# A change to a kernel

A Trainium2 kernel in raw Bass. Each change is traced through the code before it is run; then its result is given, and at the end why.

## The inputs

From the reference program:

~~~python
kernel_name = 'mk_gnn_ffn_d2_gnn_r16_cf9c41'
~~~

The reference program's inputs, by name, type and shape:

~~~text
x: float32 [625, 768]
src: int32 [10000]
dst: int32 [10000]
edge_type_34: int32 [10000]
L0_gnn_W1: float32 [768, 768]
L0_gnn_a_src1: float32 [8, 96]
L0_gnn_a_dst1: float32 [8, 96]
L0_gnn_b1: float32 [768]
L0_gnn_W2: float32 [768, 768]
L0_gnn_a_src2: float32 [1, 768]
L0_gnn_a_dst2: float32 [1, 768]
L0_gnn_b2: float32 [768]
L0_ffn_v_w: float32 [768]
L0_ffn_v_b: float32 []
L0_ffn_gate_w: float32 [768, 8]
L0_ffn_gate_b: float32 [8]
L0_ffn_w1: float32 [8, 768, 192]
L0_ffn_b1: float32 [8, 192]
L0_ffn_w2: float32 [8, 192, 768]
L0_ffn_b2: float32 [8, 768]
L0_ffn_out_w: float32 [2, 768]
L0_ffn_out_b: float32 [768]
L0_ffn_bk_scale: float32 [768]
L1_gnn_W_rel: float32 [34, 768, 768]
L1_gnn_W_root: float32 [768, 768]
L1_gnn_b_rgcn: float32 [768]
L1_gnn_W_gcn: float32 [768, 768]
L1_gnn_b_gcn: float32 [768]
L1_ffn_Wr: float32 [768, 8]
L1_ffn_w1: float32 [8, 768, 192]
L1_ffn_w3: float32 [8, 768, 192]
L1_ffn_w2: float32 [8, 192, 768]
L1_ffn_s1: float32 [768, 192]
L1_ffn_s3: float32 [768, 192]
L1_ffn_s2: float32 [192, 768]
~~~

## The kernel

This version passes the check below. Parts that the changes do not touch are left out, as marked.

~~~python
import concourse.bass as bass
from concourse import mybir
from contextlib import ExitStack, contextmanager
N, D = 625, 768
P = 125
T = N // P
K = D // 128
EDGES = 10000
EP = 125
ET = EDGES // EP
REL = 34
HEADS, HC = 8, D // 8
NE, F = 8, 192
FF = NE * F
FK = FF // 128
CAP = 196
# ... lines 17 to 20 left out
RT = 2
# ... lines 22 to 24 left out
FEW = 4
# ... lines 26 to 42 left out
MANY = -(-EDGES * MORE // ((RT + MORE - 1) * 128 + 1))
HALF = D // 2
BANK = 512
EPS = 1e-5
STAGES = [
    ("rows", [0, 0, 0, 1]), ("turn1", [0, 0, 3, 3]), ("relations_of", [1, 0, 0, 0]), ("ranks", [0, 1, 0, 0]),
    ("w1", [0, 0, 3, 2]), ("mask", [3, 2, 0, 0]), ("heads1", [HEADS - 1, HEADS, HEADS, HEADS]),
    ("last_sums", [0, 2, 0, 2]), ("turn_w2", [3, 3, 2, 2]), ("heads2", [3, 2, 1, 3]),
    ("turn3", [0, 3, 2, 0]), ("route1", [0, 0, 1, 3]), ("lists", [0, 0, 2, 0]), ("inner1", [6, 6, 0, 0]),
# ... lines 52 to 58 stand in the diff
RING = 3
# ... lines 60 to 65 stand in the diff
    return i * (2 * per) + (b * per + more)
TURN_W2 = [("turn", 0)] + [job for t in range(1, T) for job in (("turn", t), ("product", t - 1))] + [("product", T - 1)]
XT_TURNED = [0, K, K + T, K + 2 * T, K + 3 * T, 2 * K + 3 * T]
BEFORE, _n = {}, [0, 0, 0, 0]
for _name, _jobs in STAGES:
    BEFORE[_name] = list(_n)
# ... lines 72 to 75 left out
TW = P + P % 2
# ... lines 77 to 110 left out
    def sync(self):
        self.eng.wait_ge(self.own, self.n if self.extra is None else self.n + self.extra)
    def but(self, last):
        self.eng.wait_ge(self.own, self.n - last if self.extra is None else self.n - last + self.extra)
    def do(self, ins):
        self(ins)
        self.sync()
# ... lines 118 to 126 left out
def build(nc, x, src, dst, etype, w):
    f32, f32r, bf16 = mybir.dt.float32, mybir.dt.float32r, mybir.dt.bfloat16
    i32, u32, i16 = mybir.dt.int32, mybir.dt.uint32, mybir.dt.int16
    ALU, ACT, AX = mybir.AluOpType, mybir.ActivationFunctionType, mybir.AxisListType
    out = w["out"]
    z_dram = nc.dram_tensor("z_dram", [FIRST + MANY * 128, D], f32).ap()
# ... lines 133 to 139 stand in the diff
    mat_dram = nc.dram_tensor("mat_dram", [BC, 16], f32).ap()
    rho_dram = nc.dram_tensor("rho_dram", [BC, 4], f32).ap()
    green_dram = nc.dram_tensor("green_dram", [2, N], f32).ap()
    ctx = ExitStack()
    with ctx:
        def sb(name, shape, dt=f32, where=ctx):
            return where.enter_context(nc.sbuf_tensor(name, shape, dt))
        def sem(name):
            return ctx.enter_context(nc.semaphore(name))
        x_res = sb("x_res", [P, T, D])
        with ExitStack() as under:
            xn_all = sb("xn", [128, T, D], f32, under)
        xT_lo = sb("xT_lo", [128, T, K, 128], f32r)
# ... lines 153 to 160 left out
        xT_hi = sb("xT_hi", [128, T, K, TW], f32r)
# ... lines 162 to 165 left out
        ident = sb("ident", [128, 128])
# ... lines 167 to 173 left out
        comb1 = sb("comb1", [P, T, NE])
# ... lines 175 to 206 left out
        def slot(q):
            return PS[:, q * 2 * BANK:(q + 1) * 2 * BANK]
        full = [sem(f"slot{q}_full") for q in range(4)]
# ... lines 210 to 240 left out
        whole_ready, z_begun, z_filled = sem("whole_ready"), sem("z_begun"), sem("z_filled")
        ld_shared, ld_w13, ld_w2e = sem("ld_shared"), [sem(f"ld_w13_{b}") for b in range(RING)], [sem(f"ld_w2_{b}") for b in range(RING)]
        inlist2_ready, rows2_ready = sem("inlist2_ready"), sem("rows2_ready")
# ... lines 244 to 249 stand in the diff
        m_gathered, m_stored, m_split_lo = sem("m_gathered"), sem("m_stored"), sem("m_split_lo")
        m_loaded = [sem("m_loaded0"), sem("m_loaded1")]
        act_more, dve_more, pe_more = sem("act_more"), sem("dve_more"), sem("pe_more")
# ... lines 253 to 290 left out
                before = sb("before", [P, P], f32, edges)
# ... lines 292 to 303 left out
        with g:
# ... lines 305 to 312 left out
            S = sb("S", [BC, BC + 2, 8], f32, g)
# ... lines 314 to 329 left out
            w1_parts = [[sb(f"w1_{part}_{b}", [128, K, 128], f32r, g) for part in ("hi", "lo")] for b in range(SETS)]
            gate_parts = [sb(f"gate_{part}", [128, K, NE + 1], f32r, g) for part in ("hi", "lo")]
# ... lines 332 to 357 left out
        with late:
# ... lines 359 to 364 left out
            pre = sb("pre", [128, SHARED + OWN13 + 2 * OWN2], f32, late)
# ... lines 366 to 369 left out
            w13 = [pre[:, SHARED:SHARED + OWN13].rearrange("p (k f) -> p k f", k=K)]
            s2, w2e_0 = (pre[0:rows, SHARED + OWN13 + n * OWN2:SHARED + OWN13 + (n + 1) * OWN2].rearrange("p (c d) -> p c d", c=2)
                         for n, rows in enumerate((HC, 128)))
# ... lines 373 to 398 left out
            w13 += [wroot[:, :, :].rearrange("p k d -> p (k d)")[:, b * K * 2 * F:(b + 1) * K * 2 * F].rearrange("p (k f) -> p k f", k=K)
                    for b in range(2)]
            fx = [sb(f"fx{b}", [128, D], f32, g) for b in range(4)]
            fxT = [sb(f"fxT{b}", [128, K, CAP], f32, g) for b in range(2)]
            gate = [tail[:, b * 2 * CAP:(b + 1) * 2 * CAP].rearrange("p (c n) -> p c n", c=2) for b in range(2)]
            hidden = [sb(f"hidden{b}", [128, 2, CAP], f32, g) for b in range(2)]
# ... lines 405 to 408 left out
            inlist2 = [sb(f"inlist2_{b}", [P, T, RT * 128], bf16, g) for b in range(4)]
# ... lines 410 to 414 left out
            ysel = sb("ysel", [P, T, NE], f32, g)
            yrow = sb("yrow", [128, 2, T], u32, g)
            yw_all = sb("yw", [128, 2, T], f32, g)
# ... lines 418 to 426 stand in the diff
            low, high = ((0, REL - 1), (RT, RT + MORE - 1))[what]
            return eng.value_load(more_at[0:1, what, first:MANY][:, bass.ds(m, 1)], min_val=low, max_val=high)
        def number_of(eng, number, most):
# ... lines 430 to 441 left out
        psT = lambda q: slot(q)[:, 0:T * 128].rearrange("p (t c) -> p t c", c=128)
# ... lines 443 to 456 left out
        def _(sp):
# ... lines 458 to 460 left out
            sp.dma_start(x_res[:, :, :], x.rearrange("(t p) d -> p t d", p=P)).then_inc(ld_x, 16)
# ... lines 462 to 482 left out
            with sp.If(total > FEW):
                for n in range(FEW, MANY, FEW):
                    rows = min(FEW, MANY - n) * 128
                    sp.dma_start(z_dram[FIRST + n * 128:FIRST + n * 128 + rows, :], x[0:rows, :]).then_inc(z_begun, 16)
# ... lines 487 to 584 left out
            def load_w13(e, b, signal):
                for first, n, of in ((0, 0, slice(0, F)), (F, 1, slice(128, F)), (256, 1, slice(0, 128))):
                    sp.dma_start(w13[b][:, :, first:first + of.stop - of.start], v13[n][e, :, :, of]).then_inc(signal, 16)
# ... lines 588 to 601 left out
            for e in range(RING, NE):
                sp.wait_ge(inner_full, SH + 3 * (e - RING + 1))
                load_w13(e, e % RING, ld_w13[e % RING])
                sp.wait_ge(outer_full, SH + RT * (e - RING + 1))
                load_w2e(e, e % RING)
            for t in range(T):
                sp.wait_ge(tile_done, t + 1)
                for first, end in ((0, EVEN), (EVEN, P)):
                    sp.dma_start(out[t * P + first:t * P + end, :], x_res[first:end, t, :]).then_inc(out_stored, 16)
            sp.wait_ge(out_stored, 32 * T)
        @block.gpsimd
        def _(pool):
# ... lines 614 to 650 left out
            step(pool.tensor_tensor(ga, ga, in_group, ALU.subtract))
# ... lines 652 to 657 left out
            step(pool.tensor_tensor(rec[:, :, 2], dstf[:, :], gb[:, 0, :], ALU.subtract))
# ... lines 659 to 671 left out
            with step.turns(ET // AHEAD, 3) as j:
                step.do(pool.tensor_copy(idxb[:, :, :], cidx[:, :, bass.ds(j * AHEAD, AHEAD)]))
                pool.sem_inc(begun, 1)
                for n in range(AHEAD):
                    pool.indirect_dma_start(evwb[:, n:n + 1], None, inv_dram,
                                            bass.IndirectOffsetOnAxis(ap=idxb[:, 0, n:n + 1], axis=0)).then_inc(evw_loaded, 16)
                    pool.indirect_dma_start(zidxb[:, n:n + 1], None, zrow_dram,
# ... lines 679 to 687 left out
            def scatter_records(first, n):
# ... lines 689 to 691 left out
                for k in range(n):
                    pool.indirect_dma_start(edge_dram, bass.IndirectOffsetOnAxis(ap=idxb2[:, k:k + 1], axis=0), recb[:, k, :], None,
# ... lines 694 to 700 left out
            def gather_x(b, k, tiles=RT):
                pool.wait_ge(rows_ready, 2 * k + b + 1)
                pool.sem_inc(begun, 1)
                for j in range(tiles):
                    pool.indirect_dma_start(xg[b][j][:, :], None, xn_dram,
# ... lines 706 to 720 left out
            def further_gather(m):
                pool.wait_ge(dve_more, m * 11 + 8)
                pool.sem_inc(begun, 1)
                pool.indirect_dma_start(xg[0][0][:, :], None, xn_dram,
# ... lines 725 to 728 left out
            def gather_z(z_rows):
                pool.wait_ge(layer_done, 3)
                with pool.Fori(0, ET // 4) as j:
                    for b in range(4):
                        pool.wait_ge(idx_used, j * 4 + b + 1)
                        pool.sem_inc(begun, 1)
                        pool.indirect_dma_start(zg[b][0:EP, :], None, z_rows,
                                                bass.IndirectOffsetOnAxis(ap=zib[b][:, :], axis=0)).then_inc(gathered[b], 16)
            def gather_groups(z_rows):
                pool.wait_ge(layer_done, 3)
                for q in range(T * GT):
                    if q >= ZRING:
                        pool.wait_ge(msg_ready, q - ZRING + 1)
                    pool.indirect_dma_start(zrows[q % ZRING], None, z_rows,
                                            bass.IndirectOffsetOnAxis(ap=grow[:, q:q + 1], axis=0)).then_inc(gathered[q % ZRING], 16)
            for gather, rows in ((gather_z, "all"), (gather_groups, "fit")):
                with (pool.If(largest > GE) if rows == "all" else pool.Else()):
                    if rows == "fit":
# ... lines 747 to 757 left out
            for e in range(NE):
                pool.wait_ge(rows2_ready, e + 1)
                for j in range(RT):
                    k = e * RT + j
                    if k >= 4:
                        pool.wait_ge(turned, k - 3)
                    b = k % 4
                    pool.indirect_dma_start(fx[b][0:HT, :], None, xn_dram,
# ... lines 766 to 777 stand in the diff
        @block.scalar
        def _(act):
            step = Track(act, act_step)
            def evict(stage, q, k, dst_ap, src_ap, signal=None):
                act.wait_ge(full[q], BEFORE[stage][q] + k + 1)
                ins = act.activation(dst_ap, src_ap, ACT.Copy)
# ... lines 784 to 791 left out
            def sides(q):
                return slot(q).rearrange("p (b c) -> p b c", c=BANK)[0:P, :, 0:HALF]
            def unpack_high(n):
                act.wait_ge(onehots_used, ROUND[n + 1])
                step(act.activation(limb[n][:, :, :], packed(n)[:, :, REL:PK], ACT.Copy, bias=UNPACK_BIAS, scale=1.0 / PACK))
                step.do(act.activation(rel_high[n][:, :], packed_relations(n), ACT.Copy, bias=UNPACK_BIAS, scale=1.0 / PACK))
# ... lines 798 to 801 left out
            for k in range(K):
                q = 2 + k % 2
                evict("turn1", q, k // 2, xT[:, k, :].rearrange("p (t c) -> p t c", c=P), psT(q)[:, :, 0:P], xT_ready)
# ... lines 805 to 815 left out
            def exps1(b, h):
                if not isinstance(h, int) or h >= 2:
                    act.wait_ge(full[3], h + BEFORE["heads1"][3])
                for t in range(T):
                    for q, to, bias in ((1, e1[b], al[:, t, 0, bass.ds(h, 1)]), (2, e2[b], al_low[:, t, bass.ds(h, 1)])):
                        if t == 0:
                            act.wait_ge(full[q], h + BEFORE["heads1"][q] + 1)
                        ins = act.activation(to[:, t, :].rearrange("p (t c) -> p t c", c=P), psT(q)[0:P, :, 0:P],
# ... lines 824 to 830 left out
            def exps2(g):
# ... lines 832 to 834 left out
                for t in range(T):
                    for side, to, bias in ((0, e1[0], al[:, t, 0, 0:1]), (1, e2[0], al_low[:, t, 0:1])):
                        of = slot(q)[0:P, side * BANK:side * BANK + (i1 - i0) * 128].rearrange("p (i c) -> p i c", c=128)
                        step(act.activation(to[:, t, i0 * P:i1 * P].rearrange("p (i c) -> p i c", c=P), of[:, :, 0:P],
# ... lines 839 to 842 left out
            def head_scaled(b, h):
                act.wait_ge(sums_ready, h + 1)
                o = slot(3)[0:P, b * BANK:b * BANK + T * (HC + 1)].rearrange("p (t c) -> p t c", c=HC + 1)
                for t in range(T):
                    step(act.activation(xn[:, t, bass.ds(h * HC, HC)], o[:, t, 0:HC], ACT.Copy, scale=smax[:, 3 + b, t:t + 1]))
# ... lines 848 to 872 left out
            def w1_high(to, raw_part):
                step.do(act.activation(to, raw_part, ACT.Copy))
# ... lines 875 to 1003 left out
            def further_tile(m):
                mine = Track(act, act_more)
                mine.extra = m * 4
                for half in range(2):
                    act.wait_ge(m_loaded[half], m * 16 + 16)
                    mine.do(act.activation(whi[0][:, half * KH:(half + 1) * KH, :],
                                           raw[:, half * KH:(half + 1) * KH, :], ACT.Copy))
                act.wait_ge(pe_more, m * 3 + 2)
                mine.do(act.activation(xhi[0][0][:, :, :], columns_of(0), ACT.Copy))
                act.wait_ge(pe_more, m * 3 + 3)
                act.wait_ge(m_stored, m * 16 + 16)
                mine.do(act.activation(zb[0][0].rearrange("p (b c) -> p b c", b=2),
                                       slot(2).rearrange("p (b c) -> p b c", c=BANK)[:, :, 0:HALF], ACT.Copy))
# ... lines 1017 to 1024 left out
            def high(i, b, z):
                act.wait_ge(gathered[z], i * 16 + 16)
                act.wait_ge(hot_ready, i * 4 + z + 1)
                step.do(act.activation(mhi[b][0:EP, :], zg[z][0:EP, :], ACT.Copy, scale=gtmp[:, z:z + 1]))
                act.sem_inc(msg_hi, 1)
            def tile_high(n):
                q, k = MSG_SLOT[n]
                act.wait_ge(full[q], BEFORE["messages"][q] + k + 1)
                act.activation(h1_hi[:, n, :].rearrange("p (b c) -> p b c", b=2), sides(q), ACT.Copy, scale=dinv[:, n:n + 1]).then_inc(msg_hi, 1)
# ... lines 1034 to 1038 left out
            with act.Else():
                act.wait_ge(graph_ready, 1)
                for q in range(T * GT):
# ... lines 1042 to 1044 left out
                    act.activation(mhi[q % 4][:, :], zrows[q % ZRING], ACT.Copy, scale=grec[:, q, 1:2]).then_inc(msg_hi, 1)
                    if q in WHOLE_AT:
                        t = WHOLE_AT.index(q)
                        act.activation(cnt_whole[:, t, 0:HALF_N + HALF_MM], counts[:, t, 0:HALF_N + HALF_MM], ACT.Copy).then_inc(whole_ready, 1)
# ... lines 1049 to 1056 left out
            for k in range(0, K, 2):
                act.activation(gcn_hi[:, k:k + 2, :], wgcn[:, k:k + 2, :], ACT.Copy).then_inc(split_hi, 1)
            for k, (q, n) in enumerate(GCN_SUM):
                act.wait_ge(full[q], BEFORE["gcn_sum"][q] + n + 1)
                act.activation(in_halves(sum_hi, k), halves_of(q), ACT.Copy).then_inc(xT_ready, 1)
            for t, (q, n) in enumerate(TURN6):
                root(var_ready, STD_BEFORE[4] + t + 1, rstd[:, t:t + 1], t5[:, 0, t:t + 1])
                evict("turn6", q, n, xT[:, :, t * P:(t + 1) * P], columns2(q)[:, :, 0:P], xT_ready)
            def take_x(n, j):
                act.wait_ge(turned, n * RT + j + 1)
                step.do(act.activation(fxT[n % 2][:, :, j * HT:(j + 1) * HT], columns2(0)[:, :, 0:HT], ACT.Copy))
                act.sem_inc(x_taken, 1)
            def y_out(n, j):
                act.wait_ge(outer_full, SH + n * RT + j + 1)
                if n > 0:
                    act.wait_ge(y_stored[j], 16 * n)
                step.do(act.activation(yb[j][0:HT, :].rearrange("p (b c) -> p b c", b=2),
                                       slot(2)[0:HT, :].rearrange("p (b c) -> p b c", c=BANK)[:, :, 0:HALF], ACT.Copy))
# ... lines 1075 to 1080 stand in the diff
                act.sem_inc(srow_ready, 1)
            def expert_gates(n):
                act.wait_ge(inner_full, SH + 3 * n + 1)
                step.do(act.activation(gate[n % 2][0:F - 128, 1, :], slot(1)[0:F - 128, 0:CAP], ACT.Silu))
                act.sem_inc(gate_ready, 1)
                act.wait_ge(inner_full, SH + 3 * n + 2)
                step.do(act.activation(gate[n % 2][:, 0, :], slot(1)[:, BANK:BANK + CAP], ACT.Silu))
# ... lines 1088 to 1092 left out
            def shared_turned(t):
                act.wait_ge(h_turned, t + 1)
                if t >= 2:
                    act.wait_ge(outer_full, t - 1)
                step.do(act.activation(hhT[t % 2][:, :, 0:P], slot(3)[0:HC, BANK + 256:2 * BANK].rearrange("p (c n) -> p c n", c=2)[:, :, 0:P], ACT.Copy))
# ... lines 1098 to 1111 left out
            for j in range(RT):
                take_x(0, j)
            for n in range(NE):
                expert_gates(n)
                if n < 2:
                    if n == 1:
                        score_row(4)
                    for j in range(RT):
                        y_out(n, j)
                        take_x(n + 1, j)
                    score_row(3 if n == 0 else n + SPREAD_AHEAD)
# ... lines 1123 to 1133 stand in the diff
            step = Track(dve, dve_step)
            do = step.do
            def tt(o, a, b, op):
                return dve.tensor_tensor(o, a, b, op)
# ... lines 1138 to 1141 left out
            def norm_steps(n, source):
                for t in range(T):
                    for s in range(2):
                        step(dve.bn_stats(stats[:, t, s, :], source[:, t, s * HALF:(s + 1) * HALF]))
# ... lines 1146 to 1155 left out
                for t in range(T):
                    do(ts(xn[:, t, :], source[:, t, :], mv[:, t, 0:1], rstd[:, t:t + 1], ALU.subtract, ALU.mult))
                    dve.sem_inc(xn_ready, 1)
                    yield
            def norm_tile(n, source, t):
                for s in range(2):
                    step(dve.bn_stats(stats[:, t, s, :], source[:, t, s * HALF:(s + 1) * HALF]))
# ... lines 1163 to 1168 left out
                do(ts(xn[:, t, :], source[:, t, :], mv[:, t, 0:1], rstd[:, t:t + 1], ALU.subtract, ALU.mult))
# ... lines 1170 to 1229 left out
            first_norm = norm_steps(1, x_res)
            for j in range(ET):
# ... lines 1232 to 1237 left out
                if j == ET - 2 * K + AHEAD - 1:
                    dve.wait_ge(full[3], BEFORE["rows"][3] + 1)
# ... lines 1240 to 1320 left out
            def rows(q, b, n=RT):
# ... lines 1322 to 1356 left out
            def shift_steps(b, h):
# ... lines 1358 to 1365 left out
                dve.scalar_tensor_tensor(rcol[b][:, :, 1], target, 0.2, smax[:, 2, :], ALU.mult, ALU.subtract).then_inc(r_ready, 1)
# ... lines 1367 to 1431 left out
            of, tile_n = smore[:, :, :], iota16[0:1, 0:MANY]
# ... lines 1433 to 1726 left out
            for c in range(PARTED):
                dve.wait_ge(xhi_ready, c + 1)
                tt(h_low[:, c, PARTED_FROM * P:N], hT[:, c, PARTED_FROM * P:N], h_high[:, c, :].bitcast(f32),
                   ALU.subtract).then_inc(xlo_ready, 1)
                dve.wait_ge(split_hi, FK + 2 + c)
                dve.wait_ge(used, c + 1)
                tt(w2_low[:, c, :], fw2[:, c, :], w2_high[c].bitcast(f32), ALU.subtract).then_inc(split_lo, 1)
# ... lines 1734 to 1739 left out
            for t in range(T):
                q = t % 4
                dve.wait_ge(full[q], BEFORE["outer1"][q] + t // 4 + 1)
                xr = x_res[:, t, :].rearrange("p (b c) -> p b c", b=2)
# ... lines 1744 to 1874 left out
            with dve.Else():
                last_step, step.n = step.n, first_step
                def h1_out(n):
                    q, k = MSG_SLOT[n]
                    dve.wait_ge(msg_hi, T * GT + T if n == T - 1 else (n + 1) * GT + TILE_AT + 1 + n + 1)
                    do(dve.scalar_tensor_tensor(h1_lo[:, n, :].rearrange("p (b c) -> p b c", b=2),
                                                slot(q).rearrange("p (b c) -> p b c", c=BANK)[0:P, :, 0:HALF], dinv[:, n:n + 1],
                                                h1_hi[:, n, :].bitcast(f32).rearrange("p (b c) -> p b c", b=2), ALU.mult, ALU.subtract))
                    free_slot(q)
                    dve.sem_inc(h1_ready, 1)
                for q in range(T * GT):
# ... lines 1886 to 1889 left out
                    dve.scalar_tensor_tensor(mlo[q % 4][:, :], zrows[q % ZRING], grec[:, q, 1:2], mhi[q % 4][:, :].bitcast(f32),
                                             ALU.mult, ALU.subtract).then_inc(msg_ready, 1)
# ... lines 1892 to 1897 left out
            for k in range(0, K, 2):
                dve.wait_ge(split_hi, 2 * REL + SPLITS1 + k // 2 + 1)
                tt(gcn_lo[:, k:k + 2, :], wgcn[:, k:k + 2, :], gcn_hi[:, k:k + 2, :].bitcast(f32), ALU.subtract).then_inc(split_lo, 1)
            for k, (q, n) in enumerate(GCN_SUM):
                dve.wait_ge(xT_ready, XT_TURNED[4] + k + 1)
                do(tt(in_halves(sum_lo, k), halves_of(q), in_halves(sum_hi, k).bitcast(f32), ALU.subtract))
                free_slot(q)
                dve.sem_inc(xlo_ready, 1)
            for t, (q, n) in enumerate(GCN_W):
                dve.wait_ge(full[q], BEFORE["gcn_w"][q] + n + 1)
                xr = x_res[:, t, :].rearrange("p (b c) -> p b c", b=2)
                do(dve.scalar_tensor_tensor(xr, slot(q).rearrange("p (b c) -> p b c", c=BANK)[0:P, :, 0:HALF],
                                            dinv[:, t:t + 1], xr, ALU.mult, ALU.add))
                free_slot(q)
                do(tt(x_res[:, t, :], x_res[:, t, :], gbrow[:, :], ALU.add))
                if t == T - 1:
                    dve.sem_inc(layer_done, 1)
                norm_tile(4, x_res, t)
# ... lines 1916 to 1923 left out
            dve.wait_ge(full[3], BEFORE["slot3"][3] + 1)
            do(dve.tensor_copy(small[:, 2, LOGITS_WITH:T, :], slot(3)[0:P, 0:(T - LOGITS_WITH) * NE].rearrange("p (t e) -> p t e", e=NE)))
            route(2, None, False)
            score, lower, higher = small[:, 7, :, :], small[:, 4, :, :], small[:, 6, :, :]
            above, level, tied, place_row = (small[:, i, :, :] for i in (8, 9, 10, 11))
            do(dve.scalar_tensor_tensor(score, asg[:, :, :], -1.0, comb1[:, :, :], ALU.add, ALU.add))
# ... lines 1930 to 1933 left out
            def add_shared(t):
                dve.wait_ge(outer_full, t + 1)
                xr = x_res[:, t, :].rearrange("p (b c) -> p b c", b=2)
                do(tt(xr, slot(SHARED_SLOT[t]).rearrange("p (b c) -> p b c", c=BANK)[0:P, :, 0:HALF], xr, ALU.add))
                dve.sem_inc(outer_taken, 1)
            def rank(e, first, end):
                row = srow[e % 2]
                if first == 0:
                    dve.wait_ge(srow_ready, e + 1)
# ... lines 1943 to 1949 left out
            def placed(e):
# ... lines 1951 to 1953 left out
                do(dve.scalar_tensor_tensor(chosen, above[:, :, e], float(CAP), asg[:, :, e], ALU.is_lt, ALU.mult))
# ... lines 1955 to 1958 left out
                for t in range(T):
                    step(dve.tensor_scalar(inlist2[e % 4][:, t, 0:CAP], iota16[:, 0:CAP], poscol[:, t:t + 1], None, ALU.is_equal))
                step.sync()
                dve.sem_inc(inlist2_ready, 1)
            def rows2(e):
                dve.wait_ge(places_full, e + 1)
                L = slot(0)[0:HT, PLACES:PLACES + 2 * RT].rearrange("p (j c) -> p j c", c=2)
                do(dve.tensor_copy(node[0:HT, :], L[:, :, 0]))
                do(dve.scalar_tensor_tensor(xrow2[0:HT, e, :], L[:, :, 1], 128.0, node[0:HT, :], ALU.mult, ALU.add))
                dve.sem_inc(rows2_ready, 1)
            def hidden_rest(n):
                dve.wait_ge(gate_ready, SH + 2 * n + 1)
                do(tt(hidden[n % 2][0:F - 128, 1, :], gate[n % 2][0:F - 128, 1, :], slot(1)[F - 128:128, 0:CAP], ALU.mult))
            def hidden_first(n):
                dve.wait_ge(gate_ready, SH + 2 * n + 2)
# ... lines 1974 to 1984 stand in the diff
                for c, hot in enumerate((lower, higher)):
                    do(tt(ysel[:, :, :], yrow_f[:, :, :], hot, ALU.mult))
                    do(dve.tensor_reduce(yw[:, c, :], ysel[:, :, :], AX.X, ALU.add))
                do(dve.tensor_copy(yrow[:, :, :], yw_all[:, :, :]))
                dve.sem_inc(yrow_ready, 1)
                do(ts(above, above, float(CAP), None, ALU.is_lt))
                do(tt(comb1[:, :, :], comb1[:, :, :], above, ALU.mult))
                for c, hot in enumerate((lower, higher)):
                    do(tt(ysel[:, :, :], comb1[:, :, :], hot, ALU.mult))
                    do(dve.tensor_reduce(yw[:, c, :], ysel[:, :, :], AX.X, ALU.add))
# ... lines 1995 to 2022 left out
            rank(3, 3, T)
            placed(3)
            rank(4, 0, 3)
# ... lines 2026 to 2032 stand in the diff
                    rank(n + 3, 0, 3)
                if n + 2 < NE:
                    rows2(n + 2)
                if n + 3 < NE:
                    rank(n + 3, 3, T)
# ... lines 2038 to 2051 stand in the diff
                n = k + BEFORE[stage][q]
                if not isinstance(n, int) or n > 0:
                    pe.wait_ge(free[q], n)
            def piece(o, c0, n):
# ... lines 2056 to 2080 left out
            for j in range(ROUND[2], ET):
                count_chunk(j, 2)
                k = j - (ET - 2 * K)
                if k == 0:
                    pe.wait_ge(region_free, 2)
                    pe.wait_ge(groups_ready, 1)
                    take("rows", 3, 0)
# ... lines 2088 to 2090 left out
                if k >= 0 and k % 2 == 0:
                    k //= 2
                    take("turn1", 2 + k % 2, k // 2)
                    for t in range(T):
                        mm = pe.transpose(psT(2 + k % 2)[:, t, 0:P], xn[:, t, k * 128:(k + 1) * 128], ident[0:P, 0:P])
                    mm.then_inc(full[2 + k % 2], 1)
            def spread(q, column):
                for t in range(T):
                    mm = pe.transpose(psT(q)[0:P, t, 0:P], column(t).broadcast_to([P, P]), ident[0:P, 0:P])
                mm.then_inc(full[q], 1)
            def relations_of_targets():
# ... lines 2102 to 2104 left out
                for t in range(T):
                    mm = pe.transpose(slot(0)[0:P, t * REL:(t + 1) * REL], relc[:, t * P:(t + 1) * P], ident[0:REL, 0:REL])
# ... lines 2107 to 2120 left out
            for t, (q, n) in enumerate(W1_SLOT):
                take("w1", q, n)
                for k in range(K):
                    for side in range(2):
                        mm = pe.matmul(slot(q)[0:P, side * BANK:side * BANK + HALF], xT[:, k, t * P:(t + 1) * P],
                                       gw[0][:, k, side * HALF:(side + 1) * HALF], start=(k == 0), stop=(k == K - 1))
# ... lines 2127 to 2131 left out
                for i in MASKS_WITH.get(t, ()):
                    q, n = MASK_SLOT[i]
                    take("mask", q, n)
                    for m in range(T):
                        mm = pe.transpose(psT(q)[0:P, m, 0:P], cnt[:, m, i * P:(i + 1) * P], ident[0:P, 0:P])
# ... lines 2137 to 2161 left out
            for t in range(T):
                pe.wait_ge(cols_ready, t + 1)
                for h, q in ((0, 3), (1, 0)):
                    mm = pe.transpose(psT(q)[0:P, t, 0:P], al[:, t, 0, h:h + 1].broadcast_to([P, P]), ident[0:P, 0:P])
# ... lines 2166 to 2285 left out
            pe.transpose(slot(2)[:, 0:FK], b1r, ident[0:FK, 0:FK]).then_inc(full[2], 1)
# ... lines 2287 to 2481 left out
            with pe.Else():
                pe.wait_ge(ld_root, 48)
                for n in range(T):
                    for q in range(n * GT, (n + 1) * GT):
                        pe.wait_ge(msg_ready, q + 1)
                        for high, part in ((True, mhi[q % 4]), (False, mlo[q % 4])):
                            for s in range(2):
                                mm = pe.matmul(slot(MSG_SLOT[n][0])[0:P, s * BANK:s * BANK + HALF], hotf[q % 4][:, 0:P],
                                               part[:, s * HALF:(s + 1) * HALF],
# ... lines 2491 to 2501 left out
                for k in range(3):
                    take_sum(k)
                    for t in range(T - 1):
                        for rows in (h1_hi, h1_lo):
                            neighbours(k, t, rows, cnt_whole, rows is h1_hi and t == 0, False)
# ... lines 2507 to 2512 left out
                for k in range(3, K):
                    take_sum(k)
                    for t in range(T):
                        for rows in (h1_hi, h1_lo):
                            mm = neighbours(k, t, rows, cnt_whole, rows is h1_hi and t == 0, rows is h1_lo and t == T - 1)
                    mm.then_inc(full[GCN_SUM[k][0]], 1)
            def gcn_weight(t):
                q, n = GCN_W[t]
                take("gcn_w", q, n)
                for k in range(K):
# ... lines 2523 to 2525 left out
                    for n, (sums, weight) in enumerate(((sum_hi, gcn_hi), (sum_hi, gcn_lo), (sum_lo, gcn_hi))):
                        for side in range(2):
                            mm = pe.matmul(slot(q)[0:P, side * BANK:side * BANK + HALF], sums[:, k, t * P:(t + 1) * P],
                                           weight[:, k, side * HALF:(side + 1) * HALF], start=(k == 0 and n == 0), stop=(k == K - 1 and n == 2))
                mm.then_inc(full[q], 1)
            def shared_inner(t):
                pe.wait_ge(xT_ready, XT_TURNED[5] + t + 1)
                pe.wait_ge(free[t // 2], BEFORE["slot3"][t // 2])
# ... lines 2534 to 2538 left out
            def last_logits():
                pe.wait_ge(free[3], BEFORE["slot3"][3])
# ... lines 2541 to 2549 left out
            for t in range(1, T):
                gcn_weight(t)
                turn_tile("turn6", 5, t - 1, *TURN6[t - 1])
            pe.wait_ge(ld_shared, 64)
            shared_inner(0)
            turn_tile("turn6", 5, T - 1, *TURN6[T - 1])
# ... lines 2556 to 2558 left out
            def shared_turn(t):
# ... lines 2560 to 2562 left out
                for c in range(2):
                    o = BANK + 256 + c * 128
                    mm = pe.transpose(slot(3)[0:HC, o:o + P], shh[:, t, c * HC:(c + 1) * HC], ident[0:P, 0:P])
                mm.then_inc(h_turned, 1)
            def shared_outer(t, q):
                pe.wait_ge(hT_ready, t + 1)
                pe.wait_ge(h2_ready, min(2 * q + 2, T))
                if t >= 3:
                    pe.wait_ge(outer_taken, t - 1)
                for c in range(2):
                    for s in range(2):
                        mm = pe.matmul(slot(q)[0:P, s * BANK:s * BANK + HALF], hhT[t % 2][:, c, 0:P], s2[:, c, s * HALF:(s + 1) * HALF],
                                       start=(c == 0), stop=(c == 1))
                mm.then_inc(outer_full, 1)
            def score_spread(e):
                pe.wait_ge(scol_ready, e + 1)
                pe.wait_ge(srow_ready, e)
                spread(3, lambda t: scol[e % 2][:, t:t + 1])
            def list_places(e):
                pe.wait_ge(inlist2_ready, e + 1)
                for j in range(RT):
                    c = PLACES + 2 * j
                    for t in range(T):
# ... lines 2586 to 2591 stand in the diff
                if k:
                    pe.wait_ge(x_taken, k)
                for c in range(K):
                    mm = pe.transpose(slot(0)[:, c * 128:c * 128 + HT], fx[k % 4][0:HT, c * 128:(c + 1) * 128], ident[0:HT, 0:HT])
                mm.then_inc(turned, 1)
            def inner_product(e, between=lambda: None):
                weights = w13[e % RING]
                pe.wait_ge(ld_w13[e % RING], 48 * (e // RING + 1))
                pe.wait_ge(x_taken, RT * (e + 1))
                pe.wait_ge(h2_ready, SH + e)
                pe.wait_ge(outer_taken, SH - 1)
                for part, n, q, bank in INNER:
                    if part == "up":
                        between()
                        pe.wait_ge(outer_taken, SH + RT * e)
                    for k in range(K):
# ... lines 2608 to 2620 stand in the diff
            shared_inner(3)
            shared_turn(1)
            shared_inner(4)
            pe.wait_ge(hT_ready, 2)
# ... lines 2625 to 2627 left out
            pe.wait_ge(srow_ready, 1)
# ... lines 2629 to 2635 left out
            pe.wait_ge(outer_taken, 1)
            list_places(0)
            pe.wait_ge(srow_ready, 2)
# ... lines 2639 to 2648 left out
            for j in range(RT):
                outer_product(0, j)
# ... lines 2651 to 2653 left out
            for j in range(RT):
                outer_product(1, j)
# ... lines 2656 to 2659 left out
            for e in range(2, NE):
# ... lines 2661 to 2663 left out
                outer_product(e, 0)
                if e + 1 < NE:
                    turn_x(e + 1, 1)
                if e + SPREAD_AHEAD < NE:
                    score_spread(e + SPREAD_AHEAD)
# ... lines 2669 to 2675 stand in the diff
    "L0_gnn_a_dst1",
    "L0_gnn_b1",
    "L0_gnn_W2",
    "L0_gnn_a_src2",
# ... lines 2680 to 2705 left out
def kernel(**inputs):
# ... lines 2707 to 2711 left out
    for name in ["x", "src", "dst", "edge_type_34"] + _WEIGHTS:
# ... lines 2713 to 2716 left out
        aps[name] = nc.dram_tensor(f"in_{name}", a.shape, mybir.dt.from_np(a.dtype), kind="ExternalInput").ap()
    aps["out"] = nc.dram_tensor("out_0", (N, D), mybir.dt.float32, kind="ExternalOutput").ap()
# ... lines 2719 to 2721 left out
~~~

## The check

Each version is built for the chip and then run in the instruction-level simulator with its race detector on. The run must end, and the outputs must be finite and agree with the reference within bounds. A version can fail by a data race, a semaphore race, a deadlock, NaN or inf, wrong values, a read of memory that it has not written, or a refusal by the build. The simulator fills memory that was never written with NaN and refuses most reads of bytes that still belong to an earlier tile.

## Change 1, to the kernel above

~~~diff
--- before.py
+++ after.py
@@ -52,7 +52,7 @@
     ("outer1", [2, 1, 1, 1]),
     ("turn4", [0, 2, 2, 1]), ("relations", [REL + EXTRA, REL, REL + EXTRA, REL]),
     ("messages", [1, 2, 1, 1]), ("gcn_sum", [1, 2, 2, 1]), ("gcn_w", [0, 0, 2, 3]),
-    ("turn6", [2, 2, 1, 0]), ("slot3", [0, 0, 0, 1 + NE]),
+    ("turn6", [2, 2, 1, 0]), ("slot3", [0, 0, 0, 1 + NE + RT]),
 ]
 SH = T
 HT = CAP // 2
@@ -60,6 +60,8 @@
 SPREAD_AHEAD = 4
 LOGITS_WITH = 3
 PLACES = 768
+FINAL = NE - 1
+JOINED_SLOT = (1, 3, 2, 0, 1)
 assert CAP % 2 == 0 and 2 * CAP <= BANK
 INNER = (("both", 1, 1, 0), ("gate", 0, 1, 1), ("up", 2, 2, 0))
 def at(i, b, per, more=0):
@@ -133,7 +135,7 @@
     inv_dram = nc.dram_tensor("inv_dram", [REL * N, 1], f32).ap()
     zrow_dram = nc.dram_tensor("zrow_dram", [REL * N, 1], u32).ap()
     xn_dram = nc.dram_tensor("xn_dram", [T * 128, D], f32).ap()
-    y_dram = nc.dram_tensor("y_dram", [NE * CAP, D], f32).ap()
+    y_dram = nc.dram_tensor("y_dram", [FINAL * CAP, D], f32).ap()
     edge_dram = nc.dram_tensor("edge_dram", [T * GE, 4], f32).ap()
     v_dram = nc.dram_tensor("v_dram", [N], f32).ap()
     comb_dram = nc.dram_tensor("comb_dram", [NE, N], f32).ap()
@@ -244,6 +246,7 @@
         turned, x_taken, inner_full, gate_ready, h2_ready = sem("turned"), sem("x_taken"), sem("inner_full"), sem("gate_ready"), sem("h2_ready")
         h_turned, hT_ready, outer_full, outer_taken = sem("h_turned"), sem("hT_ready"), sem("outer_full"), sem("outer_taken")
         places_full = sem("places_full")
+        hots_ready, y_hi, y_lo, joined = sem("hots_ready"), sem("y_hi"), sem("y_lo"), sem("joined")
         y_stored, scol_ready, srow_ready, yrow_ready = [sem("y_stored0"), sem("y_stored1")], sem("scol_ready"), sem("srow_ready"), sem("yrow_ready")
         tile_done = sem("tile_done")
         y_lower_gathered, y_gathered = sem("y_lower_gathered"), [sem(f"y_gathered{t}") for t in range(1, T)]
@@ -418,9 +421,13 @@
             yw = yw_all[0:P, :, :]
             picked = sb("picked", [P, 2, T], f32, g)
             xrow2 = sb("xrow2", [128, NE, RT], u32, g)
+            ident16 = sb("ident16", [P, P], bf16, g)
+            y_split = [[xT_lo[:, :, :, :].rearrange("p t k c -> p (t k c)")[:, (part * RT + j) * D:(part * RT + j + 1) * D] for j in range(RT)]
+                       for part in range(2)]
+            hots = [xT_hi[:, :, :, :].rearrange("p t k c -> p (t k) c")[:, j * T:(j + 1) * T, 0:P] for j in range(RT)]
             y_parts = lambda b: [b[:, :, :].rearrange("p k f -> p (k f)")[:, i * D:(i + 1) * D] for i in range(3)]
             y_lower = y_parts(w13[0]) + [fx[1][:, :], fx[2][:, :]]
-            y_higher = y_parts(w13[1]) + [fx[3][:, :], sb("yg9", [128, D], f32, g)[:, :]]
+            y_higher = y_parts(w13[(FINAL - 1) % RING]) + [fx[3][:, :], sb("yg9", [128, D], f32, g)[:, :]]
         def relation_at(eng, n):
             return eng.value_load(order_at[0:1, :][:, bass.ds(n, 1)], min_val=0, max_val=REL - 1)
         def extra_of(eng, m, what, first=0):
@@ -766,12 +773,12 @@
                                             bass.IndirectOffsetOnAxis(ap=xrow2[0:HT, e, j:j + 1], axis=0)).then_inc(x_gathered[b // 2][b % 2], 16)
             pool.wait_ge(yrow_ready, 1)
             for b in range(2):
-                pool.wait_ge(y_stored[b], 16 * (NE - 1))
+                pool.wait_ge(y_stored[b], 16 * (FINAL - 1))
             for t in range(T):
-                pool.indirect_dma_start(y_lower[t], None, y_dram[0:(NE - 1) * CAP, :],
+                pool.indirect_dma_start(y_lower[t], None, y_dram[0:(FINAL - 1) * CAP, :],
                                         bass.IndirectOffsetOnAxis(ap=yrow[:, 0, t:t + 1], axis=0)).then_inc(y_lower_gathered, 16)
             for b in range(2):
-                pool.wait_ge(y_stored[b], 16 * NE)
+                pool.wait_ge(y_stored[b], 16 * FINAL)
             for t in range(T):
                 pool.indirect_dma_start(y_higher[t], None, y_dram,
                                         bass.IndirectOffsetOnAxis(ap=yrow[:, 1, t:t + 1], axis=0)).then_inc(y_gathered[max(t - 1, 0)], 16)
@@ -1075,6 +1082,13 @@
                 act.sem_inc(outer_taken, 1)
                 row = n * CAP + j * HT
                 act.dma_start(y_dram[row:row + HT, :], yb[j][0:HT, :]).then_inc(y_stored[j], 16)
+            def y_last(j):
+                act.wait_ge(outer_full, SH + FINAL * RT + j + 1)
+                of = slot(0 if j else 2)[0:HT, :].rearrange("p (b c) -> p b c", c=BANK)[:, :, 0:HALF]
+                act.activation(y_split[0][j][0:HT, :].rearrange("p (b c) -> p b c", b=2), of, ACT.Copy).then_inc(y_hi, 1)
+            def hot_out(j):
+                act.wait_ge(full[3], BEFORE["slot3"][3] + 1 + NE + j + 1)
+                act.activation(hots[j][0:HT, :, :], psT(3)[0:HT, :, 0:P], ACT.Copy).then_inc(hots_ready, 1)
             def score_row(k):
                 act.wait_ge(full[3], BEFORE["slot3"][3] + 1 + k + 1)
                 step.do(act.activation(srow[k % 2][:, :, :], psT(3)[0:P, :, 0:P], ACT.Copy))
@@ -1123,11 +1137,16 @@
                     continue
                 if n + 1 < NE:
                     take_x(n + 1, 0)
+                if n == FINAL:
+                    for j in range(RT):
+                        y_last(j)
+                    continue
                 y_out(n, 0)
-                if n + 1 < NE:
-                    take_x(n + 1, 1)
+                take_x(n + 1, 1)
                 if n + SPREAD_AHEAD < NE:
                     score_row(n + SPREAD_AHEAD)
+                elif n >= FINAL - RT:
+                    hot_out(n - (FINAL - RT))
                 y_out(n, 1)
         @block.vector
         def _(dve):
@@ -1974,11 +1993,19 @@
                 dve.wait_ge(inner_full, SH + 3 * n + 3)
                 do(tt(hidden[n % 2][:, 0, :], gate[n % 2][:, 0, :], slot(2)[:, 0:CAP], ALU.mult))
                 dve.sem_inc(h2_ready, 1)
+            def add_lower():
+                dve.wait_ge(y_lower_gathered, 16 * T)
+                for t in range(T):
+                    step(dve.scalar_tensor_tensor(x_res[:, t, :], y_lower[t][0:P, :], yw[:, 0, t:t + 1], x_res[:, t, :], ALU.mult, ALU.add))
+                step.sync()
             def row_tables():
                 do(tt(ysel[:, :, :], asg[:, :, :], rev[:, :].unsqueeze(1).broadcast_to([P, T, NE]), ALU.mult))
                 do(dve.tensor_reduce(yw[:, 0, :], ysel[:, :, :], AX.X, ALU.max))
                 do(tt(lower, ysel[:, :, :], yw[:, 0, :].unsqueeze(2).broadcast_to([P, T, NE]), ALU.is_equal))
                 do(tt(higher, asg[:, :, :], lower, ALU.subtract))
+                do(tt(higher[:, :, FINAL - 1], higher[:, :, FINAL - 1], lower[:, :, FINAL - 1], ALU.add))
+                step(dve.memset(higher[:, :, FINAL], 0.0))
+                do(dve.memset(lower[:, :, FINAL - 1], 0.0))
                 do(ts(ysel[:, :, :], rev[:, :].unsqueeze(1).broadcast_to([P, T, NE]), float(-CAP), float(NE * CAP), ALU.mult, ALU.add))
                 do(dve.scalar_tensor_tensor(yrow_f[:, :, :], above, float(CAP - 1), ysel[:, :, :], ALU.min, ALU.add))
                 do(dve.memset(yw_all[:, :, :], 0.0))
@@ -2026,7 +2053,10 @@
             rows2(3)
             rank(4, 3, T)
             placed(4)
+            do(dve.tensor_copy(ident16[:, :], ident[0:P, 0:P]))
             for n in range(2, NE):
+                if n == FINAL:
+                    add_lower()
                 hidden_rest(n)
                 hidden_first(n)
                 if n + 3 < NE:
@@ -2038,14 +2068,26 @@
                     placed(n + 3)
                 elif n + 3 == NE:
                     row_tables()
-            dve.wait_ge(y_lower_gathered, 16 * T)
+            def add_higher(t):
+                dve.wait_ge(y_gathered[max(t - 1, 0)], 32 if t < 2 else 16)
+                do(dve.scalar_tensor_tensor(x_res[:, t, :], y_higher[t][0:P, :], yw[:, 1, t:t + 1], x_res[:, t, :], ALU.mult, ALU.add))
+            def last_low(j):
+                dve.wait_ge(y_hi, j + 1)
+                of = slot(0 if j else 2)[0:HT, :].rearrange("p (b c) -> p b c", c=BANK)[:, :, 0:HALF]
+                lanes = lambda a: a[0:HT, :].rearrange("p (b c) -> p b c", b=2)
+                tt(lanes(y_split[1][j]), of, lanes(y_split[0][j]).bitcast(f32), ALU.subtract).then_inc(y_lo, 1)
+            add_higher(0)
+            add_higher(1)
+            last_low(0)
+            add_higher(2)
+            last_low(1)
+            add_higher(3)
+            add_higher(4)
             for t in range(T):
-                step(dve.scalar_tensor_tensor(x_res[:, t, :], y_lower[t][0:P, :], yw[:, 0, t:t + 1], x_res[:, t, :], ALU.mult, ALU.add))
-            step.sync()
-            for t in range(T):
-                dve.wait_ge(y_gathered[max(t - 1, 0)], 32 if t < 2 else 16)
-                dve.scalar_tensor_tensor(x_res[:, t, :], y_higher[t][0:P, :], yw[:, 1, t:t + 1], x_res[:, t, :],
-                                         ALU.mult, ALU.add).then_inc(tile_done, 1)
+                dve.wait_ge(joined, t + 1)
+                xr = x_res[:, t, :].rearrange("p (b c) -> p b c", b=2)
+                dve.scalar_tensor_tensor(xr, slot(JOINED_SLOT[t]).rearrange("p (b c) -> p b c", c=BANK)[0:P, :, 0:HALF],
+                                         comb1[:, t, FINAL:NE], xr, ALU.mult, ALU.add).then_inc(tile_done, 1)
         @block.tensor
         def _(pe):
             def take(stage, q, k):
@@ -2586,6 +2628,15 @@
                         mm = pe.matmul(slot(0)[0:HT, c:c + 2], inlist2[e % 4][:, t, j * HT:(j + 1) * HT], node_of[:, t, :],
                                        start=(t == 0), stop=(t == T - 1))
                 mm.then_inc(places_full, 1)
+            def turn_hots(j):
+                pe.wait_ge(inlist2_ready, NE)
+                if j == 0:
+                    pe.wait_ge(srow_ready, NE)
+                else:
+                    pe.wait_ge(hots_ready, j)
+                for t in range(T):
+                    mm = pe.matmul(psT(3)[0:HT, t, 0:P], inlist2[FINAL % 4][:, t, j * HT:(j + 1) * HT], ident16[:, :], start=True, stop=True)
+                mm.then_inc(full[3], 1)
             def turn_x(e, j):
                 k = e * RT + j
                 pe.wait_ge(x_gathered[k % 4 // 2][k % 2], 16 * (REL // 2 + (k % 2 == 0) + k // 4 + 1))
@@ -2608,13 +2659,14 @@
                         mm = pe.matmul(slot(q)[:, bank * BANK:bank * BANK + CAP], weights[:, k, n * 128:(n + 1) * 128], fxT[e % 2][:, k, :],
                                        start=(k == 0), stop=(k == K - 1))
                     mm.then_inc(inner_full, 1)
-            def outer_product(e, j):
+            def outer_product(e, j, q=2):
                 pe.wait_ge(h2_ready, SH + e + 1)
-                pe.wait_ge(outer_taken, SH + RT * e + j)
+                if q == 2:
+                    pe.wait_ge(outer_taken, SH + RT * e + j)
                 pe.wait_ge(ld_w2e[e % RING], 32 * (e // RING + 1))
                 for c, rows in enumerate((128, F - 128)):
                     for s in range(2):
-                        mm = pe.matmul(slot(2)[0:HT, s * BANK:s * BANK + HALF], hidden[e % 2][0:rows, c, j * HT:(j + 1) * HT],
+                        mm = pe.matmul(slot(q)[0:HT, s * BANK:s * BANK + HALF], hidden[e % 2][0:rows, c, j * HT:(j + 1) * HT],
                                        w2e[e % RING][0:rows, c, s * HALF:(s + 1) * HALF], start=(c == 0), stop=(c == 1))
                 mm.then_inc(outer_full, 1)
             shared_turn(0)
@@ -2669,7 +2721,27 @@
                 if e + 2 < NE:
                     pe.wait_ge(x_taken, RT * (e + 2))
                     list_places(e + 2)
-                outer_product(e, 1)
+                if FINAL - RT <= e < FINAL:
+                    turn_hots(e - (FINAL - RT))
+                outer_product(e, 1, 0 if e == FINAL else 2)
+            def join(t, j):
+                q = JOINED_SLOT[t]
+                for part in range(2):
+                    for side in range(2):
+                        mm = pe.matmul(slot(q)[0:P, side * BANK:side * BANK + HALF], hots[j][0:HT, t, :],
+                                       y_split[part][j][0:HT, side * HALF:(side + 1) * HALF], start=(j == 0 and part == 0), stop=(j == RT - 1 and part == 1))
+                if j == RT - 1:
+                    mm.then_inc(joined, 1)
+            pe.wait_ge(hots_ready, RT)
+            for j in range(RT):
+                pe.wait_ge(y_lo, j + 1)
+                for t in range(3):
+                    join(t, j)
+            for t in range(3, T):
+                if t == 4:
+                    pe.wait_ge(tile_done, 1)
+                for j in range(RT):
+                    join(t, j)
 _WEIGHTS = [
     "L0_gnn_W1",
     "L0_gnn_a_src1",
~~~

### Trace

1. The diff, hunk by hunk:
 - STAGES: "slot3" entry for q=3 grows from 1+NE to 1+NE+RT. New FINAL=7 and JOINED_SLOT=(1,3,2,0,1).
 - y_dram shrinks from 8*196 to 7*196 rows.
 - New semaphores hots_ready, y_hi, y_lo, joined.
 - SBUF: ident16 new; y_split is a view of xT_lo, hots a view of xT_hi; y_higher moves from w13[1] to w13[(FINAL-1)%RING]. y_lower is a context line, unchanged.
 - gpsimd: lower gather waits on y_stored 16*6 instead of 16*7, and higher on 16*7 instead of 16*8.
 - scalar: y_last and hot_out; expert 7 no longer goes through y_out.
 - vector: add_lower, edits of row_tables, ident16 copy, add_lower called at n=7, new tail.
 - tensor: turn_hots, the q argument of outer_product, and join.

2. Slot 3 counts. "slot3" is the last STAGES entry, so its own numbers shift no BEFORE. Increments of full[3] in it: one for logits, eight score spreads, two turn_hots. hot_out(j) waits BEFORE+1+8+j+1, i.e. +10 and +11, which are the turn_hots. turn_hots(0) waits srow_ready 8, so the last score row has been copied out of slot 3; turn_hots(1) waits hots_ready 1. Closed.

3. Deadlock at e=5? PE: outer(5,0), turn_x(6,1), list_places(7), turn_hots(0), outer(5,1). ACT at n=5: y_out(5,0), take_x(6,1), hot_out(0), y_out(5,1). The orders match. inlist2_ready 8 comes from placed(7) at vector n=4, earlier. Closed. add_lower at n=7 waits on the lower gather, which needs y_stored 96 (experts 0..5) and yrow_ready from n=5; neither needs expert 7. Closed.

4. row_tables. The lower expert is the one equal to the maximum of asg*rev, and higher is asg minus lower. Can lower be 7? With two experts per token and rev falling with the index, no. A token with lower=6 has higher=7; the new lines put 6 into higher, clear column 7 of higher and column 6 of lower. Lower rows then lie in experts 0..5, within y_dram[0:6*196], and higher rows within 7*196. A token with no entry left gets row 0 with weight 0. The second memset touches other bytes than the first, and the add before them is under do. Closed; the expert 7 weight is read from comb1 column 7, shape [P,1].

5. PSUM in the tail. outer(7,0) fills slot 2, outer(7,1) slot 0. Slot 0's turned columns were taken before inner(7) (x_taken 16). y_last reads slot 2 then slot 0; last_low(j) waits y_hi j+1 and raises y_lo. join of t=0..2 uses slots 1, 3, 2 after hots_ready 2 and y_lo 1; slot 2's reader last_low(0) is finished by then. t=3 in slot 0 comes after y_lo 2. t=4 reuses slot 1 after tile_done 1. Each join has start at j=0, part 0 and each half sits in its own bank. Closed.

6. New operands. y_split takes 4*768=3072 of xT_lo's 5*6*128=3840 elements. hots uses 10 of xT_hi's 30 rows of TW=126. Both are float32r and are written by ScalarE or VectorE from PSUM, which the Trainium skill's PSUM page allows. ident16 is written before the PE use only if an order exists: its do() stands after placed(4), before placed(5) at n=2, and turn_hots waits inlist2_ready 8, which comes later on the vector queue. Closed. Other readers of xT_lo and xT_hi near the end are in left-out lines; not decided here.

7. The landing buffers of the gathers. `y_lower = y_parts(w13[0]) + [fx[1], fx[2]]`. `y_higher = y_parts(w13[(FINAL - 1) % RING]) + ...`; (7-1)%3 = 6%3 = 0. So y_higher[0..2] and y_lower[0..2] are the same bytes: w13[0], thirds 0, 1, 2 of 768 elements. Before the change, higher was w13[1]. Is there anything that orders the two sets of writes and the reads?
 The gpsimd code after the lower gather is printed whole: `pool.wait_ge(y_stored[b], 16 * FINAL)` for b=0,1, then the higher gather. No wait on y_lower_gathered and none on a vector semaphore. y_stored 112 needs y_out(6,*), which needs outer(6,*), which needs hidden_first(6). On the vector queue, `if n == FINAL: add_lower()` stands after hidden_first(6), at n=7. So y_stored 112 implies nothing about add_lower having read y_lower[0..2], nor about the lower gather's completion.
 The Trainium skill's DMA page says that two DMAs through one engine or queue are not ordered and only the completion semaphore orders them. So the higher gather's write of w13[0] is unordered with the lower gather's write and with add_lower's reads. The suspicion stands.

8. The other occupant of w13[0]. load_w13(6, 6%3=0) places expert 6's weights there, and inner_product(6) reads `weights = w13[e % RING]`. The lower gather now waits only for y_stored 96, i.e. experts 0..5 stored. Previously 112 meant expert 6's outer product had finished, and so its inner one. Now, after outer(5,1), PE goes on to inner(6) while ACT's y_out(5,1) and its DMA finish; Pool may then start writing w13[0]. Can another wait of Pool help? yrow_ready comes at vector n=5; rows2_ready 8 at n=5; gather k=15 waits turned 12, i.e. turn_x(5,1). None follows inner(6). So the gather's writes and the PE reads of w13[0] are unordered as well.

9. fx[2]. The gather k=14 (e=7, j=0) uses b=14%4=2. turn_x(7,0) reads fx[2], and inner(7) needs its result. The lower gather for t=4 writes fx[2] after y_stored 96 only, which does not imply that turn_x(7,0), run around expert 6, has happened, nor that gather k=14 has landed. Unordered again. fx[1] (k=13) was read by turn_x(6,1), printed before outer(5,1); closed. fx[3] (k=15) is read by turn_x(7,1) before outer(6,1), hence before y_stored[1] 112; closed.

10. Weighing. Steps 7, 8 and 9 are the same kind: unordered accesses to SBUF between DMA writes and DMA, PE or DVE accesses. They hold on every schedule, since no semaphore chain joins them. The earliest met is the lower gather against inner(6) on w13[0]; the higher gather over the lower rows follows. Wrong values would also follow, but the race detector should report the unordered access first. The counts, PSUM reuse and deadlock checks close. The forecast is a data race.

Verdict before the run: it fails with a data race (chance of passing: 4 in 100).

### Result

The version failed with a data race.

~~~text
RaceCondition: Single-core race (core 0)
WRITE(pre) without proper synchronization with prior op READ(pre) which is PE instruction #6645, but this WRITE is only synchronized with PE instructions through #6644. The current op is SDMA packets on SWDGE queue 0 (qPoolDynamic) engines 0,1,2,3,4,5,6,7,8,9,10,11,12,13,14,15 (#412 on engine 0).
Prior Instruction I-12365 :  PE Matmult wait:S[outer_taken]>=4 out=[dt.float32@PS_set+1024:[[4096, 128], [1, 196]]] in=[dt.float32@fxT0_set:[[1176, 128], [1, 196]], dt.float32@pre_set+2480:[[7728, 128], [1, 128]]] start_tensor_calc=True stop_tensor_calc=False tile_size=(128, 128) tile_position=(0, 0) 
Current Instruction I-1613 :  PL DMACopy out=[dt.float32@pre_set+2352:[[7728, 128], [1, 768]]] in=[dt.float32@y_dram_set:[[768, 1176], [1, 768]], dt.uint32@yrow_set:[[10, 128], [1, 1]], R[Pool_last_index_1611]] queue=qPoolDynamic mode=Copy oob_is_err=True cce_op=AluOpType.bypass single_packet=False ant_dge_precooked=False  update:S[y_lower_gathered]+=16
~~~

## Trying a fix

Step 8 found it: the message's write at `pre_set+2352` is the lower gather into `w13[0]`, and its read, `fxT0_set` with `pre_set+2480`, fits expert 6's inner product. Steps 7 and 9 give the sibling clashes. Each landing buffer needs an earlier last reader: `w13[2]` and `yg9`.

~~~diff
--- before.py
+++ after.py
@@ -427,6 +427,6 @@
             hots = [xT_hi[:, :, :, :].rearrange("p t k c -> p (t k) c")[:, j * T:(j + 1) * T, 0:P] for j in range(RT)]
             y_parts = lambda b: [b[:, :, :].rearrange("p k f -> p (k f)")[:, i * D:(i + 1) * D] for i in range(3)]
-            y_lower = y_parts(w13[0]) + [fx[1][:, :], fx[2][:, :]]
-            y_higher = y_parts(w13[(FINAL - 1) % RING]) + [fx[3][:, :], sb("yg9", [128, D], f32, g)[:, :]]
+            y_lower = y_parts(w13[(FINAL - 2) % RING]) + [fx[1][:, :], sb("yg9", [128, D], f32, g)[:, :]]
+            y_higher = y_parts(w13[(FINAL - 1) % RING]) + [fx[2][:, :], fx[3][:, :]]
         def relation_at(eng, n):
             return eng.value_load(order_at[0:1, :][:, bass.ds(n, 1)], min_val=0, max_val=REL - 1)
~~~

Expert 5 is the last user of `w13[2]`, so `y_stored` 96 covers its reads. `fx[2]` now waits for 112, which follows `take_x(7, 0)`. The two gathers share no buffer, and the space total is unchanged. Left-out readers of `wroot`, `xT_lo` or `xT_hi`, or a fault in the new tail that the first race hid, remain a risk, though the printed chains close. A pass is likely. Chance of passing: 88 in 100.

The patched version passed the check.

The run confirms that the patched buffers leave no race that the detector sees and right values in the simulator; the patched version was not run on a chip. It cures the fault: the lower gather now writes `w13[2]`, whose last reader, expert 5's inner product, is covered by the unchanged count of 96. No wait is added, and the two gathers share no buffer. It gives up nothing of the change. The `fx[2]` swap was not tested alone, so the run does not prove that it was needed.

## Why change 1 failed

The rule is that every earlier read and write of a buffer must be ordered before the DMA that overwrites it, here by the waits in front of that DMA. Before the change, the count of 16·7 = 112 covered expert 6, and that protected the same `w13[0]` line; 96 covers only experts 0 to 5. A chip could be harmed too: the Trainium skill's architecture page calls unsynced concurrent access to one memory a real hazard, and here weights could be overwritten mid-product.

The trace in hindsight. The forecast of a data race was right. Step 8 decided it, and step 10 ranked this access first. Step 10's "Wrong values would also follow" says more than is shown: an unordered write may also land late enough to harm nothing.

Step 7's overlap of `y_higher` with `y_lower` and step 9's `fx[2]` are real in the code but not reported; the patched version has neither. Step 4's "rev falling with the index" rests on a left-out line, and so does step 9's place for `turn_x(7,0)`; the printed `take_x(n + 1, 0)` before `y_out(n, 0)` is what puts its read before the count of 112. Step 6 left other readers of `xT_lo` and `xT_hi` open; the patched version keeps those views and passed, which settles them for the simulator only.

To carry over. When a change lowers the count that a DMA waits for before it writes into reused buffers, recompute for each destination (ring index and last user) which earlier reads and writes the smaller count still covers, and check that buffers moved by the same change do not now coincide without something that orders their uses.
